# A change to a kernel

A Trainium2 kernel in raw Bass. Each change is traced through the code before it is run; then its result is given, and at the end why.

## The inputs

From the reference program:

~~~python
kernel_name = 'mk_early_fusion_d1_tok_img2048_r4_8fb439'
~~~

The reference program's inputs, by name, type and shape:

~~~text
x: float32 [8, 256, 64, 2]
txt: float32 [8, 77, 512]
L0_tok_log_dt: float32 [256]
L0_tok_B_ri: float32 [256, 64, 2]
L0_tok_inv_A_real: float32 [256, 64]
L0_tok_A_imag: float32 [256, 64]
L0_attn_w_qkv: float32 [512, 1536]
L0_attn_w_out: float32 [512, 512]
L0_attn_decay_param: float32 [16]
L0_ffn_w1: float32 [2048, 512]
L0_ffn_b1: float32 [2048]
L0_ffn_gamma: float32 [2048]
L0_ffn_beta: float32 [2048]
L0_ffn_w2: float32 [512, 2048]
L0_ffn_b2: float32 [512]
~~~

## The kernel

This version passes the check below. Parts that the changes do not touch are left out, as marked.

~~~python
import concourse.bass as bass
from concourse import mybir
from contextlib import ExitStack
P = 128
BATCH = 8
N_ROWS = 256
N_STATE = 64
TXT = 77
D = 512
SEQ = N_ROWS + TXT
HEADS = 16
FF = 2048
STEP_T = P // BATCH
TILES = -(-SEQ // STEP_T)
SEQ_PAD = TILES * STEP_T
ROW_TILES = N_ROWS // STEP_T
LAST_T = SEQ - (TILES - 1) * STEP_T
PAIRS = N_ROWS // 2
TP = STEP_T // 2
LO = 64
HI = D // LO
DC = D // P
FC = FF // P
FG = FF // 512
LN_EPS = 1e-5
QUANT_EPS = 1e-5
DEN_EPS = 1e-6
ROUND = 12582912.0
def early_fusion_kernel(nc, x, txt, log_dt, B_ri, inv_A_real, A_imag, w_qkv, w_out, decay_param,
# ... lines 30 to 35 left out
    MULT, ADD, SUB, MAX, MIN = ALU.mult, ALU.add, ALU.subtract, ALU.max, ALU.min
    tokens = nc.dram_tensor("token_rows", (BATCH, SEQ_PAD, D), f32, kind="Internal").ap()
    ctx = ExitStack()
    with ctx:
        def sb(name, shape, dt=f32):
            return ctx.enter_context(nc.sbuf_tensor(name, shape, dt))
        def sem(name):
            return ctx.enter_context(nc.semaphore(name))
        wqkv_sb = sb("wqkv_sb", [P, DC, 3 * D])
        wout_sb = sb("wout_sb", [P, DC, D])
# ... lines 46 to 52 stand in the diff
        coef = sb("coef", [P, 2, PAIRS, BATCH])
        low = sb("low", [P, 2, TP, LO])
        high = sb("high", [P, 2, TP, P])
        kprod = sb("kprod", [P, 2, TP * LO])
        kst = sb("kst", [P, TP * LO])
        h_sb = sb("h_sb", [P, 2, D])
        xn = sb("xn", [P, D])
        xT = sb("xT", [P, DC, P])
        attn_work = sb("attn_work", [P, 4 * 2 * D])
        eqk = attn_work[:, 0:2 * D].rearrange("p (a n) -> p a n", a=2)
        rqk = attn_work[:, 2 * D:4 * D].rearrange("p (a n) -> p a n", a=2)
# ... lines 64 to 88 stand in the diff
        par = high[:, :, :, :].rearrange("p a b c -> p (a b) c")
        p_ia, p_im, p_zp, p_zi, p_1m, p_1p, p_den, p_u, p_v, p_ar, p_ai, p_gr, p_gi = (
# ... lines 91 to 94 left out
        round_up, round_down, neg_half = col(0), col(1), col(2)
        mean1, rstd1, ve1 = col(4, 2), col(6), col(7)
        mean2, rstd2, ve2 = col(8, 2), col(10), col(11)
        mean3, rstd3, ve3 = col(12, 2), col(14), col(15)
        am2, ra2, sc2, am3, ra3, sc3, inv3 = (col(16 + i) for i in range(7))
        r1 = col(23)
        amx2, amx3 = col(24), col(25)
        w_abs, w_mean, w_scale = col(26, 2), col(28, 2), col(30, 2)
        hdt, ldt, ddt = col(32, 2), col(34, 2), col(36, 2)
        dec = col(40, DC)
        dec_e = col(44, DC)
# ... lines 106 to 112 stand in the diff
        par_in = sem("par_in"); x_in = sem("x_in"); wqkv_in = sem("wqkv_in"); wout_in = sem("wout_in")
        w1_in = sem("w1_in"); w2_in = sem("w2_in"); bc_in = sem("bc_in"); txt_in = sem("txt_in")
        dec_in = sem("dec_in"); zero_in = sem("zero_in"); b2_in = sem("b2_in")
        const_done = sem("const_done"); bias_done = sem("bias_done"); dA_out = sem("dA_out"); gp_const = sem("gp_const")
        par_exp = sem("par_exp"); dec_exp = sem("dec_exp")
        ct_ready = sem("ct_ready"); planes_T = sem("planes_T"); planes_out = sem("planes_out")
        tables_ready = sem("tables_ready"); dve_chain = sem("dve_chain"); dec_ready = sem("dec_ready")
        high_clear = sem("high_clear")
        w_abs_done = sem("w_abs_done"); w_sum_done = sem("w_sum_done"); w_ternary = sem("w_ternary")
        wT_done = sem("wT_done"); wT_out = sem("wT_out"); scan_clear = sem("scan_clear")
        low_prod = sem("low_prod"); k_operands = sem("k_operands"); k_mm = sem("k_mm")
        kst_ready = sem("kst_ready"); k_stored = sem("k_stored")
        h_in = sem("h_in"); st1 = sem("st1"); mv1 = sem("mv1"); ve1_ready = sem("ve1_ready")
        rstd1_ready = sem("rstd1_ready")
        xn_ready = sem("xn_ready"); xn_T = sem("xn_T"); xT_ready = sem("xT_ready")
        qkv_done = sem("qkv_done"); exps_ready = sem("exps_ready"); phi_ready = sem("phi_ready")
# ... lines 129 to 134 stand in the diff
        ra2_ready = sem("ra2_ready"); sc2_ready = sem("sc2_ready"); z1_ready = sem("z1_ready")
        z1_T = sem("z1_T"); xqT_ready = sem("xqT_ready"); h1b_ready = sem("h1b_ready")
        ff1_done = sem("ff1_done"); gpre_ready = sem("gpre_ready"); gelu_ready = sem("gelu_ready")
        st3 = sem("st3"); mv3 = sem("mv3"); ve3_ready = sem("ve3_ready"); rstd3_ready = sem("rstd3_ready")
        yg_ready = sem("yg_ready"); y_ready = sem("y_ready"); amx3_ready = sem("amx3_ready")
# ... lines 140 to 146 stand in the diff
        def wait_apart(eng, semaphore, value):
            if not is_static(value):
                eng.to_reg(value)
            eng.wait_ge(const_done, 1)
            eng.wait_ge(semaphore, value)
        def wait_reuse(eng, semaphore, value):
            if not is_static(value) or value > 0:
                eng.wait_ge(semaphore, value)
        def all_steps(eng, step):
# ... lines 156 to 158 left out
                step(i * 2, 0, True)
                step(i * 2 + 1, 1, True)
# ... lines 161 to 167 stand in the diff
        def has(s, ahead):
            return not is_static(s) or 0 <= s + ahead < TILES
        @block.sync
        def _(sp):
            sp.dma_start(ldt, log_dt.rearrange("(q r) -> q r", r=2)).then_inc(par_in, 16)
            sp.dma_start(p_ia, inv_A_real.rearrange("(q r) n -> q (r n)", r=2)).then_inc(par_in, 16)
            sp.dma_start(p_im, A_imag.rearrange("(q r) n -> q (r n)", r=2)).then_inc(par_in, 16)
            sp.dma_start(b_raw, B_ri.rearrange("(q r) n z -> q (r n z)", r=2)).then_inc(par_in, 16)
            sp.dma_start(x_raw, x.rearrange("c (q r) n z -> q c (r n z)", r=2)).then_inc(x_in, 16)
# ... lines 177 to 193 left out
            def load_h(t, half):
                sp.dma_start(h_sb[:, half, :],
                             tokens[:, bass.ds(t * STEP_T, STEP_T), :].rearrange("c t f -> c t f")
                             ).then_inc(h_in, 16)
            def store_rows(t):
                sp.wait_ge(kst_ready, t + 1)
                for r in range(2):
                    for c in range(BATCH):
                        src = kst[r * 64 + c * HI:r * 64 + (c + 1) * HI, :].rearrange("a (q b) -> a q b", b=LO)
                        dst = tokens[c, bass.ds(t * STEP_T + r, TP, step=2), :] if is_static(t) else \
                            tokens[c, bass.ds(t * STEP_T, STEP_T), :].rearrange("(q r) l -> r q l", r=2)[r]
                        if is_static(t):
                            dst = tokens[c, t * STEP_T:(t + 1) * STEP_T, :].rearrange(
# ... lines 207 to 235 stand in the diff
            sp.wait_ge(wT_out, FC)
            sp.dma_start(b2_bc, b2.rearrange("(a n) -> a n", a=1).to_broadcast([P, D])).then_inc(b2_in, 16)
            sp.wait_ge(wT_out, 2 * FC)
            for dst, src in ((b1_bc, b1), (gamma_bc, gamma), (beta_bc, beta)):
                sp.dma_start(dst, src.rearrange("(a n) -> a n", a=1).to_broadcast([P, FF])).then_inc(bc_in, 16)
            sp.wait_ge(txt_in, 16)
            sp.wait_ge(zero_in, 16 * BATCH)
            all_steps(sp, step)
            sp.wait_ge(out_stored, 16 * (TILES - 1 + BATCH))
        @block.gpsimd
        def _(pool):
            nc.gpsimd.memset(kst[:, :], 0.0).then_inc(gp_const, 1)
            nc.gpsimd.memset(ident[:, :], 0.0).then_inc(gp_const, 1)
            nc.gpsimd.memset(neg_half, -0.5).then_inc(gp_const, 1)
# ... lines 250 to 255 stand in the diff
                    q = slice(q0, q0 + TP)
                else:
                    q = bass.ds(q0, TP)
                def lo(r):
                    return tab[:, r, 0, q, :].unsqueeze(2).to_broadcast([P, TP, 8, 8])
                def mid(r):
                    return tab[:, r, 1, q, :].unsqueeze(3).to_broadcast([P, TP, 8, 8])
# ... lines 263 to 279 left out
            def coefs(t):
                q0 = t * TP
                q = slice(q0, q0 + TP) if is_static(t) else bass.ds(q0, TP)
                def co(r):
                    return coef[:, r, q, :].unsqueeze(3).to_broadcast([P, TP, 8, 8])
                def top(r):
                    return tab[:, r, 2, q, :].unsqueeze(2).to_broadcast([P, TP, 8, 8])
                prod = [kprod[:, i, :].rearrange("p (q j i) -> p q j i", j=8, i=8) for i in range(2)]
                n = 14 * t
                for r, (a0, b0, a1, b1_, op) in enumerate(
                        ((co(0), top(0), co(1), top(1), ADD), (co(1), top(0), co(0), top(1), SUB))):
                    wait_apart(pool, low_prod, n + 6 + 4 * r)
                    nc.gpsimd.tensor_tensor(prod[0], a0, b0, MULT).then_inc(low_prod, 1)
                    nc.gpsimd.tensor_tensor(prod[1], a1, b1_, MULT).then_inc(low_prod, 1)
                    pool.wait_ge(low_prod, n + 6 + 4 * r + 2)
                    for e in range(2):
                        ins = nc.gpsimd.tensor_tensor(
                            high[64 * e:64 * e + 64, r, :, 64 * e:64 * e + 64],
                            kprod[64 * e:64 * e + 64, 0, :].rearrange("p (q j) -> p q j", q=TP),
                            kprod[64 * e:64 * e + 64, 1, :].rearrange("p (q j) -> p q j", q=TP), op)
                        ins.then_inc(low_prod, 1)
                pool.wait_ge(low_prod, n + 14)
                nc.gpsimd.sem_inc(k_operands, 1)
            def rstd(t, ve, ve_sem, dst, dst_sem):
                pool.wait_ge(ve_sem, t + 1)
                nc.gpsimd.tensor_tensor(dst, ve, neg_half, ALU.pow).then_inc(dst_sem, 1)
# ... lines 306 to 317 stand in the diff
                    if is_static(s):
# ... lines 319 to 324 stand in the diff
            pool.wait_ge(high_clear, 1)
            pool.wait_ge(tables_ready, 1)
            for t in (0, 1):
                powers(t)
                coefs(t)
# ... lines 330 to 333 left out
        def _(act):
# ... lines 335 to 348 left out
            def w_evacuate(i0, dst):
                for i in range(i0, i0 + FC):
                    act.wait_ge(wT_done, i + 1)
                    nc.scalar.activation(dst(i - i0), ps_f[i % 2][:, :].rearrange("p (a n) -> p a n", a=4),
                                         ACT.Identity, bias=round_down).then_inc(wT_out, 1)
            def rows_out(t):
                act.wait_ge(k_mm, t + 1)
                if not is_static(t) or t > 0:
                    act.wait_ge(k_stored, t * (16 * N_KDMA))
                else:
# ... lines 359 to 398 stand in the diff
                                         ACT.Identity, bias=round_down).then_inc(xqT_ready, 1)
            w_sum(w1_raw, w1_in, w1T[:, :, :].rearrange("p a n -> p (a n)"), 0)
            rows_out(0)
            rows_out(1)
            w_evacuate(0, lambda f: w1T[:, :, f * P:(f + 1) * P])
            step(-2, 0, True)
            w_sum(w2_raw, w2_in, w2T[:, :, :].rearrange("p a n -> p (a n)"), 1)
            w_evacuate(FC, lambda i: w2T[:, 4 * (i % 4):4 * (i % 4) + 4, (i // 4) * P:(i // 4 + 1) * P])
            step(-1, 1, True)
            all_steps(act, step)
        @block.vector
        def _(dve):
            count = [0]
            def link(ins):
                count[0] += 1
                ins.then_inc(dve_chain, 1)
                dve.wait_ge(dve_chain, count[0])
# ... lines 416 to 425 stand in the diff
            def halves(plane):
                return plane.rearrange("p (r n) -> p r n", r=2)
            hdt_b = hdt.unsqueeze(2).to_broadcast([P, 2, N_STATE])
            link(V.tensor_tensor(halves(p_zp), halves(p_zp), hdt_b, MULT))
            link(V.tensor_tensor(halves(p_zi), halves(p_im), hdt_b, MULT))
            link(V.tensor_scalar(p_1m, p_zp, -1.0, 1.0, MULT, ADD))
            link(V.tensor_scalar(p_1p, p_zp, 1.0, None, ADD))
# ... lines 433 to 454 left out
            u = [prep[:, i, 0:1024].rearrange("p (c n) -> p c n", c=BATCH) for i in range(2)]
            link(V.tensor_tensor(u[0], cz[:, 0], gr_b, MULT))
            link(V.tensor_tensor(u[1], cz[:, 1], gi_b, MULT))
            link(V.tensor_tensor(ct[:, 0], u[0], u[1], SUB))
            link(V.tensor_tensor(u[0], cz[:, 0], gi_b, MULT))
            link(V.tensor_tensor(u[1], cz[:, 1], gr_b, MULT))
            V.scalar_tensor_tensor(ct[:, 1], u[0], -1.0, u[1], MULT, SUB).then_inc(ct_ready, 1)
            dve.wait_ge(planes_T, 1)
# ... lines 463 to 469 stand in the diff
                    dve.wait_ge(planes_out, 4)
                V.tensor_tensor(prep[:, 0, 0:P], r0, r0, MULT)
                V.tensor_tensor(prep[:, 1, 0:P], i0, i0, MULT)
                link(V.scalar_tensor_tensor(i1, r0, 2.0, i0, MULT, MULT))
                link(V.tensor_tensor(r1_, prep[:, 0, 0:P], prep[:, 1, 0:P], SUB))
# ... lines 475 to 482 left out
            for k in (1, 2):
# ... lines 484 to 492 left out
                ins = V.tensor_tensor(tab[:, 1, :, :, n:2 * n], w[0], w[1], ADD)
# ... lines 494 to 505 left out
            def ternary(raw, i):
# ... lines 507 to 509 left out
                for j in range(4):
                    part = raw[:, 2048 * j:2048 * (j + 1)]
# ... lines 512 to 521 left out
            def norm1_apply(t, half):
                dve.wait_ge(rstd1_ready, t + 1)
                if not is_static(t) or t > 0:
                    dve.wait_ge(xn_T, t)
                V.tensor_scalar(xn[:, :], h_sb[:, half, :], mean1[:, 0:1], rstd1, SUB, MULT
                                ).then_inc(xn_ready, 1)
            def feature_maps(t):
                for n, i in enumerate((1, 0)):
                    dve.wait_ge(exps_ready, 4 * t + 2 * n + 2)
                    V.scalar_tensor_tensor(kx[:, 1, :] if i else eqk[:, 0, :], eqk[:, i, :], 1.0, rqk[:, i, :],
                                           MIN, ADD).then_inc(phi_ready, 1)
                dve.wait_ge(phi_ready, 2 * t + 1)
                V.tensor_tensor(kx[:, 0, :], kx[:, 1, :], ps_v[:, :], MULT).then_inc(kv_ready, 1)
                state = scan.rearrange("p a (k c t) -> p a k c t", k=DC, c=BATCH)
                first = kx.rearrange("p a (k c t) -> p a k c t", k=DC, c=BATCH)
# ... lines 537 to 548 stand in the diff
                    V.tensor_tensor_scan(scan[:, a, :], decay_pattern[:, :], kx[:, a, :], 0.0, MULT, ADD
                                         ).then_inc(scanned, 1)
                dve.wait_ge(phi_ready, 2 * t + 2)
                dve.wait_ge(scanned, 2 * t + 1)
# ... lines 553 to 568 stand in the diff
                dve.wait_ge(h1_ready, t + 1)
                V.bn_stats(stats2, h1[:, half, :]).then_inc(st2, 1)
# ... lines 571 to 573 left out
                V.tensor_scalar(ve2, mean2[:, 1:2], LN_EPS, None, ADD).then_inc(ve2_ready, 1)
            def quantise1(t, half):
# ... lines 576 to 580 left out
                V.tensor_reduce(amx2, xc, AX.X, MAX, apply_absolute_value=True).then_inc(amx2_ready, 1)
                dve.wait_ge(amx2_ready, t + 1)
                V.tensor_scalar(am2, amx2, QUANT_EPS, None, MAX).then_inc(am2_ready, 1)
                dve.wait_ge(am2_ready, t + 1)
                V.reciprocal(ra2, am2).then_inc(ra2_ready, 1)
                V.tensor_scalar(r1, am2, w_mean[:, 0:1], 1.0 / 127.0, MULT, MULT).then_inc(r1_ready, 1)
                dve.wait_ge(ra2_ready, t + 1)
# ... lines 588 to 611 stand in the diff
                dve.wait_ge(y_ready, t + 1)
                V.tensor_reduce(amx3, y, AX.X, MAX, apply_absolute_value=True).then_inc(amx3_ready, 1)
                dve.wait_ge(amx3_ready, t + 1)
# ... lines 615 to 652 stand in the diff
            dve.wait_ge(wT_out, 2 * FC)
            step(-1, 1, True)
            dve.wait_ge(bc_in, 48)
            dve.wait_ge(b2_in, 16)
            all_steps(dve, step)
        @block.tensor
        def _(pe):
            def T(dst, src):
                return nc.tensor.transpose(dst, src, ident[:, :])
            pe.wait_ge(const_done, 1)
            pe.wait_ge(ct_ready, 1)
            T(ps_t[:, 0:P], p_ar)
            T(ps_t[:, P:2 * P], p_ai).then_inc(planes_T, 1)
            for bank, r, c0 in ((ps_q, 0, 0), (ps_k, 0, 4), (ps_v, 1, 0), (ps_f0, 1, 4)):
                for c in range(4):
                    ins = T(bank[:, c * P:(c + 1) * P], ct[:, r, c0 + c, :])
# ... lines 669 to 675 stand in the diff
                    pe.wait_ge(w_ternary, 4 * i + order(n)[0] + 1)
                    if FC * i + n >= 2:
                        pe.wait_ge(wT_out, FC * i + n - 1)
                    for a in range(4):
                        ins = T(ps_f[n % 2][:, a * P:(a + 1) * P], raw[:, order(n)[1 + a]:order(n)[1 + a] + P])
                    ins.then_inc(wT_done, 1)
            def rows_mm(t):
                pe.wait_ge(k_operands, t + 1)
                if not is_static(t) or t > 0:
                    pe.wait_ge(kst_ready, t)
                for q in range(TP):
                    for r in range(2):
# ... lines 688 to 703 stand in the diff
                                                   wqkv_sb[:, k, w0 + f * P:w0 + (f + 1) * P], xT[:, k, :],
# ... lines 705 to 765 stand in the diff
                        pe.wait_ge(xT_ready, s + 3)
                    for k in range(DC):
                        ins = T(ps_t[:, k * P:(k + 1) * P], xc[:, k * P:(k + 1) * P])
                    ins.then_inc(z1_T, 1)
            pe.wait_ge(planes_out, 4)
            pe.wait_ge(dA_out, 1)
            w_total(0)
# ... lines 773 to 778 stand in the diff
            w_total(1)
            w_transpose(1, w2_raw, lambda n: (n // 4, *((n // 4) * FF + (4 * (n % 4) + a) * P for a in range(4))))
# ... lines 781 to 804 left out
~~~

## The check

Each version is built for the chip and then run in the instruction-level simulator with its race detector on. The run must end, and the outputs must be finite and agree with the reference within bounds. A version can fail by a data race, a semaphore race, a deadlock, NaN or inf, wrong values, a read of memory that it has not written, or a refusal by the build. The simulator fills memory that was never written with NaN and refuses most reads of bytes that still belong to an earlier tile.

## Change 1, to the kernel above

~~~diff
--- before.py
+++ after.py
@@ -46,7 +46,9 @@
         w1T = sb("w1T", [P, DC, FF], bf16)
         w2T = sb("w2T", [P, FC, D], bf16)
         ident = sb("ident", [P, P])
-        head_ones = sb("head_ones", [P, P])
+        ones = sb("ones", [P, P])
+        head_sum = sb("head_sum", [P, DC, HEADS])
+        head_spread = sb("head_spread", [HEADS, D])
         decay_pattern = sb("decay_pattern", [P, D])
         small = sb("small", [P, 96])
         tab = sb("tab", [P, 2, 3, PAIRS, 8])
@@ -64,25 +66,24 @@
         kx = attn_work[:, 4 * D:6 * D].rearrange("p (a n) -> p a n", a=2)
         scan = attn_work[:, 6 * D:8 * D].rearrange("p (a n) -> p a n", a=2)
         squares = attn_work[:, 0:2 * 9 * P].rearrange("p (r l n) -> p r l n", r=2, l=9)
-        outT = sb("outT", [P, D])
-        ones = outT[:, 0:P]
+        den_inv = rqk[0:HEADS, 1, 0:P]
         arena = sb("arena", [P, 2, FC * D])
         w1_raw = arena[:, 0, :]
         w2_raw = arena[:, 1, :]
-        g = arena[:, 0, 0:FF]
-        y = arena[:, 0, FF:2 * FF]
-        z3 = arena[:, 0, 2 * FF:3 * FF]
-        yqT = arena[:, 0, 3 * FF:3 * FF + FF // 2].bitcast(bf16).rearrange("p (f n) -> p f n", f=FC)
+        ff = [arena[:, 0, 0:FF], arena[:, 0, FF:2 * FF]]
+        yqT = arena[:, 0, 2 * FF:2 * FF + FF // 2].bitcast(bf16).rearrange("p (f n) -> p f n", f=FC)
+        FREE = 2 * FF + FF // 2
+        b2_bc = arena[:, 0, FREE:FREE + D]
+        xqT = arena[:, 0, FREE + D:FREE + D + D // 2].bitcast(bf16).rearrange("p (f n) -> p f n", f=DC)
+        outT = arena[:, 0, FREE + 2 * D:FREE + 3 * D]
         b1_bc = arena[:, 1, 0:FF]
         gamma_bc = arena[:, 1, FF:2 * FF]
         beta_bc = arena[:, 1, 2 * FF:3 * FF]
         LATE = 3 * FF
-        b2_bc = arena[:, 0, 3 * FF + FF // 2:3 * FF + FF // 2 + D]
         h1 = arena[:, 1, LATE:LATE + 2 * D].rearrange("p (a n) -> p a n", a=2)
         xc = arena[:, 1, LATE + 2 * D:LATE + 3 * D]
         out_sb = arena[:, 1, LATE + 3 * D:LATE + 4 * D]
-        xqT = arena[:, 0, 3 * FF + FF // 2 + D:3 * FF + FF // 2 + D + D // 2].bitcast(bf16).rearrange(
-            "p (f n) -> p f n", f=DC)
+        carry = arena[:, 0, FREE + 3 * D:FREE + 3 * D + 64].rearrange("p (a k c) -> p a k c", a=2, k=DC)
         x_raw = arena[:, 1, 0:2048].rearrange("p (c n) -> p c n", c=BATCH)
         prep = arena[:, 1, 2048:2048 + 3072].rearrange("p (a n) -> p a n", a=2)
         ct = arena[:, 1, 5120:5120 + 2048].rearrange("p (r c n) -> p r c n", r=2, c=BATCH)
@@ -106,7 +107,6 @@
         stats1 = col(48, 6)
         stats2 = col(54, 6)
         stats3 = col(60, 24)
-        carry = sb("carry", [P, 2, DC, BATCH])
         banks = [ctx.enter_context(nc.psum_tensor(f"bank{i}", [P, 512], f32)) for i in range(8)]
         ps_t, ps_q, ps_k, ps_v, ps_f0, ps_f1, ps_o, ps_s = banks
         ps_f = [ps_f0, ps_f1]
@@ -129,6 +129,7 @@
         kv_ready = sem("kv_ready"); carry_ready = sem("carry_ready"); carried = sem("carried")
         scanned = sem("scanned"); qs_ready = sem("qs_ready"); num_ready = sem("num_ready")
         den_done = sem("den_done"); den_clipped = sem("den_clipped"); dinv_ready = sem("dinv_ready")
+        spread_done = sem("spread_done")
         outT_ready = sem("outT_ready"); wout_done = sem("wout_done"); h1_ready = sem("h1_ready")
         st2 = sem("st2"); mv2 = sem("mv2"); ve2_ready = sem("ve2_ready"); rstd2_ready = sem("rstd2_ready")
         xc_ready = sem("xc_ready"); amx2_ready = sem("amx2_ready"); am2_ready = sem("am2_ready")
@@ -140,7 +141,7 @@
         am3_ready = sem("am3_ready"); ra3_ready = sem("ra3_ready"); sc3_ready = sem("sc3_ready")
         z3_ready = sem("z3_ready"); z3_T = sem("z3_T"); yqT_ready = sem("yqT_ready")
         ff2_done = sem("ff2_done"); out_ready = sem("out_ready"); out_stored = sem("out_stored")
-        r1_ready = sem("r1_ready")
+        r1_ready = sem("r1_ready"); inv3_ready = sem("inv3_ready")
         N_KDMA = 16
         K_LEAD = 4
         block = ctx.enter_context(nc.Block())
@@ -161,7 +162,7 @@
             with eng.Fori(6, 9) as i:
                 step(i * 2, 0, False)
                 step(i * 2 + 1, 1, False)
-            for s in (18, 19, 20):
+            for s in range(18, TILES + 1):
                 step(s, s % 2, False)
         def is_static(v):
             return isinstance(v, int)
@@ -207,29 +208,35 @@
                                 "(q r) l -> r q l", r=2)[r]
                         sp.dma_start(dst.rearrange("q (a b) -> a q b", b=LO), src).then_inc(k_stored, 16)
             def step(s, half, rows):
-                if not is_static(s):
-                    stored = sp.snap((s + 3) * (16 * N_KDMA))
-                    summed = sp.snap(s + 1)
-                    sp.wait_ge(const_done, 1)
-                if has(s, 2):
-                    if not is_static(s) or s >= 0:
-                        sp.wait_ge(h1_ready, s + 1 if is_static(s) else summed)
-                    if rows:
-                        sp.wait_ge(k_stored, stored if not is_static(s) else (s + 3) * (16 * N_KDMA))
-                    else:
-                        sp.wait_ge(k_stored, ROW_TILES * 16 * N_KDMA)
-                    load_h(s + 2, half)
-                if rows:
-                    store_rows(s + K_LEAD)
-                if not is_static(s) or s >= 0:
-                    sp.wait_ge(out_ready, s + 1)
-                    if not is_static(s) or s < TILES - 1:
-                        sp.dma_start(out[:, bass.ds(s * STEP_T, STEP_T), :], out_sb).then_inc(out_stored, 16)
+                if has(s, 3):
+                    stored = (s + 4) * (16 * N_KDMA) if rows else ROW_TILES * 16 * N_KDMA
+                    summed = s + 2
+                    loaded = (s + 3) * 16
+                    if not is_static(s):
+                        stored = sp.snap(stored) if rows else stored
+                        summed = sp.snap(summed)
+                        loaded = sp.snap(loaded)
+                if has(s, -1):
+                    sp.wait_ge(out_ready, s)
+                    if not is_static(s) or s < TILES:
+                        sp.dma_start(out[:, bass.ds((s - 1) * STEP_T, STEP_T), :], out_sb
+                                     ).then_inc(out_stored, 16)
                     else:
                         for c in range(BATCH):
                             sp.dma_start(out[c, (TILES - 1) * STEP_T:SEQ, :],
                                          out_sb[c * STEP_T:c * STEP_T + LAST_T, :]).then_inc(out_stored, 16)
+                if has(s, 3):
+                    sp.wait_ge(const_done, 1)
+                    if not is_static(s) or s >= -1:
+                        sp.wait_ge(h1_ready, summed)
+                    sp.wait_ge(h_in, loaded)
+                    sp.wait_ge(k_stored, stored)
+                    load_h(s + 3, 1 - half)
+                if rows:
+                    store_rows(s + K_LEAD)
             store_rows(0)
+            sp.wait_ge(k_stored, 16 * N_KDMA)
+            load_h(0, 0)
             store_rows(1)
             step(-2, 0, True)
             step(-1, 1, True)
@@ -250,6 +257,20 @@
             pool.wait_ge(gp_const, 3)
             nc.gpsimd.affine_select(out=ident[:, :], in_=ident[:, :], compare_op=ALU.not_equal, fill=1.0,
                                     base=0, pattern=[[-1, P]], channel_multiplier=1).then_inc(const_done, 1)
+            nc.gpsimd.memset(head_sum[:, :, :], 1.0).then_inc(gp_const, 1)
+            nc.gpsimd.memset(head_spread[:, :], 1.0).then_inc(gp_const, 1)
+            pool.wait_ge(gp_const, 5)
+            nc.gpsimd.affine_select(out=head_sum[:, :, :], in_=head_sum[:, :, :], compare_op=ALU.is_ge, fill=0.0,
+                                    base=0, pattern=[[P, DC], [-32, HEADS]], channel_multiplier=1
+                                    ).then_inc(gp_const, 1)
+            nc.gpsimd.affine_select(out=head_spread[:, :], in_=head_spread[:, :], compare_op=ALU.is_ge, fill=0.0,
+                                    base=0, pattern=[[1, D]], channel_multiplier=-32).then_inc(gp_const, 1)
+            pool.wait_ge(gp_const, 7)
+            nc.gpsimd.affine_select(out=head_sum[:, :, :], in_=head_sum[:, :, :], compare_op=ALU.is_ge, fill=0.0,
+                                    base=31, pattern=[[-P, DC], [32, HEADS]], channel_multiplier=-1
+                                    ).then_inc(gp_const, 1)
+            nc.gpsimd.affine_select(out=head_spread[:, :], in_=head_spread[:, :], compare_op=ALU.is_ge, fill=0.0,
+                                    base=31, pattern=[[-1, D]], channel_multiplier=32).then_inc(gp_const, 1)
             def powers(t):
                 q0 = t * TP
                 if is_static(t):
@@ -306,12 +327,10 @@
             def step(s, half, rows):
                 if has(s, 2):
                     rstd(s + 2, ve1, ve1_ready, rstd1, rstd1_ready)
-                if rows and not (is_static(s) and False):
+                if rows:
                     powers(s + K_LEAD)
-                if not is_static(s) or s >= 0:
+                if has(s, 0):
                     rstd(s, ve3, ve3_ready, rstd3, rstd3_ready)
-                if rows:
-                    coefs(s + K_LEAD)
                 if has(s, 1):
                     rstd(s + 1, ve2, ve2_ready, rstd2, rstd2_ready)
                     pool.wait_ge(xc_ready, s + 2)
@@ -319,6 +338,8 @@
                         pool.wait_ge(b2_in, 16)
                     nc.gpsimd.tensor_tensor(h1[:, 1 - half, :], h1[:, 1 - half, :], b2_bc, ADD
                                             ).then_inc(h1b_ready, 1)
+                if rows:
+                    coefs(s + K_LEAD)
             pool.wait_ge(ct_ready, 1)
             pool.wait_ge(planes_T, 1)
             nc.gpsimd.memset(high[:, :, :, :], 0.0).then_inc(high_clear, 1)
@@ -359,40 +380,40 @@
                     act.wait_ge(zero_in, 16 * BATCH)
                 nc.scalar.activation(kst[:, :], ps_s[:, :], ACT.Copy).then_inc(kst_ready, 1)
             def step(s, half, rows):
-                ff = not is_static(s) or s >= 0
-                if has(s, 1):
-                    t = s + 1
-                    act.wait_ge(qkv_done, 3 * t + 3)
-                    if not is_static(s) or s >= 0:
-                        act.wait_ge(outT_ready, t)
-                    for i, src in ((1, ps_k), (0, ps_q)):
-                        nc.scalar.activation(eqk[:, i, :], src[:, :], ACT.Exp).then_inc(exps_ready, 1)
-                        nc.scalar.activation(rqk[:, i, :], src[:, :], ACT.Relu).then_inc(exps_ready, 1)
-                if ff:
+                if has(s, -1):
+                    t = s - 1
+                    wait_reuse(act, ff2_done, t)
                     for j in range(FG):
-                        act.wait_ge(gpre_ready, 4 * s + j + 1)
-                        nc.scalar.activation(g[:, 512 * j:512 * j + 512], g[:, 512 * j:512 * j + 512],
-                                             ACT.Gelu).then_inc(gelu_ready, 1)
+                        act.wait_ge(z3_T, 4 * t + j + 1)
+                        nc.scalar.activation(yqT[:, 4 * j:4 * j + 4, :],
+                                             ps_f[j % 2][:, :].rearrange("p (a n) -> p a n", a=4),
+                                             ACT.Identity, bias=round_down).then_inc(yqT_ready, 1)
                 if has(s, 2):
                     t = s + 2
                     act.wait_ge(xn_T, t + 1)
-                    if not is_static(s) or t > 0:
-                        act.wait_ge(qkv_done, 3 * t)
+                    wait_reuse(act, qkv_done, 3 * t)
                     nc.scalar.activation(xT[:, :, :], ps_t[:, :].rearrange("p (a n) -> p a n", a=DC),
                                          ACT.Copy).then_inc(xT_ready, 1)
+                if has(s, 0):
+                    for j in range(FG):
+                        act.wait_ge(gpre_ready, 4 * s + j + 1)
+                        part = ff[half][:, 512 * j:512 * j + 512]
+                        nc.scalar.activation(part, part, ACT.Gelu).then_inc(gelu_ready, 1)
+                if has(s, 2):
+                    t = s + 2
+                    wait_reuse(act, outT_ready, t)
+                    for n, (i, src) in enumerate(((1, ps_k), (0, ps_q))):
+                        act.wait_ge(qkv_done, 3 * t + 1 + n)
+                        nc.scalar.activation(eqk[:, i, :], src[:, :], ACT.Exp).then_inc(exps_ready, 1)
+                        nc.scalar.activation(rqk[:, i, :], src[:, :], ACT.Relu).then_inc(exps_ready, 1)
+                if has(s, 0):
+                    act.wait_ge(sc3_ready, s + 1)
+                    for j in range(FG):
+                        part = ff[half][:, 512 * j:512 * j + 512]
+                        nc.scalar.activation(part, part, ACT.Identity, bias=round_up, scale=sc3
+                                             ).then_inc(z3_ready, 1)
                 if rows:
                     rows_out(s + K_LEAD)
-                if ff:
-                    act.wait_ge(sc3_ready, s + 1)
-                    for j in range(FG):
-                        nc.scalar.activation(z3[:, 512 * j:512 * j + 512], y[:, 512 * j:512 * j + 512],
-                                             ACT.Identity, bias=round_up, scale=sc3).then_inc(z3_ready, 1)
-                    wait_reuse(act, ff2_done, s)
-                    for j in range(FG):
-                        act.wait_ge(z3_T, 4 * s + j + 1)
-                        nc.scalar.activation(yqT[:, 4 * j:4 * j + 4, :],
-                                             ps_f[j % 2][:, :].rearrange("p (a n) -> p a n", a=4),
-                                             ACT.Identity, bias=round_down).then_inc(yqT_ready, 1)
                 if has(s, 1):
                     act.wait_ge(z1_T, s + 2)
                     nc.scalar.activation(xqT, ps_t[:, :].rearrange("p (a n) -> p a n", a=DC),
@@ -416,10 +437,7 @@
             V = nc.vector
             link(V.memset(round_up, ROUND))
             V.memset(round_down, -ROUND).then_inc(bias_done, 1)
-            link(V.memset(ones, 1.0))
-            link(V.memset(head_ones[:, :], 0.0))
-            for j in range(4):
-                V.memset(head_ones[32 * j:32 * j + 32, 32 * j:32 * j + 32], 1.0)
+            link(V.memset(ones[:, :], 1.0))
             dve.wait_ge(par_in, 64)
             dve.wait_ge(par_exp, 2)
             link(V.tensor_scalar(hdt, ddt, 0.5, None, MULT))
@@ -463,7 +481,6 @@
             V.tensor_copy(squares[:, :, 0, :], ps_t[:, 0:2 * P].rearrange("p (r n) -> p r n", r=2)
                           ).then_inc(dA_out, 1)
             dve.wait_ge(dA_out, 1)
-            link(V.memset(carry[:, :, :, :], 0.0))
             for i in range(8):
                 r0, i0, r1_, i1 = squares[:, 0, i], squares[:, 1, i], squares[:, 0, i + 1], squares[:, 1, i + 1]
                 if i == 0:
@@ -537,12 +554,12 @@
                 if not is_static(t) or t > 0:
                     dve.wait_ge(scanned, 2 * t)
                 for a in range(2):
-                    V.tensor_tensor(carry[:, a, :, :], state[:, a, :, :, STEP_T - 1],
+                    V.tensor_tensor(carry[:, a], state[:, a, :, :, STEP_T - 1],
                                     dec.unsqueeze(2).to_broadcast([P, DC, BATCH]), MULT).then_inc(carry_ready, 1)
                 dve.wait_ge(kv_ready, t + 1)
                 for a in range(2):
                     dve.wait_ge(carry_ready, 2 * t + 1 + a)
-                    V.tensor_tensor(first[:, a, :, :, 0], first[:, a, :, :, 0], carry[:, a, :, :], ADD
+                    V.tensor_tensor(first[:, a, :, :, 0], first[:, a, :, :, 0], carry[:, a], ADD
                                     ).then_inc(carried, 1)
                 for a in (1, 0):
                     dve.wait_ge(carried, 2 * t + 2)
@@ -553,16 +570,16 @@
                 V.tensor_tensor(rqk[:, 0, :], eqk[:, 0, :], scan[:, 1, :], MULT).then_inc(qs_ready, 1)
                 dve.wait_ge(scanned, 2 * t + 2)
                 V.tensor_tensor(eqk[:, 0, :], eqk[:, 0, :], scan[:, 0, :], MULT).then_inc(num_ready, 1)
+            def invert(t):
+                dve.wait_ge(den_done, t + 1)
+                V.tensor_scalar(den_inv, ps_k[0:HEADS, 0:P], DEN_EPS, None, MAX).then_inc(den_clipped, 1)
+                dve.wait_ge(den_clipped, t + 1)
+                V.reciprocal(den_inv, den_inv).then_inc(dinv_ready, 1)
             def divide(t):
-                dve.wait_ge(den_done, t + 1)
-                V.tensor_scalar(rqk[:, 1, :], ps_k[:, :], DEN_EPS, None, MAX).then_inc(den_clipped, 1)
-                dve.wait_ge(den_clipped, t + 1)
-                V.reciprocal(rqk[:, 1, :], rqk[:, 1, :]).then_inc(dinv_ready, 1)
-                dve.wait_ge(dinv_ready, t + 1)
+                dve.wait_ge(spread_done, t + 1)
                 dve.wait_ge(num_ready, t + 1)
-                if not is_static(t) or t > 0:
-                    dve.wait_ge(wout_done, t)
-                V.tensor_tensor(outT[:, :], eqk[:, 0, :], rqk[:, 1, :], MULT).then_inc(outT_ready, 1)
+                wait_reuse(dve, wout_done, t)
+                V.tensor_tensor(outT[:, :], eqk[:, 0, :], ps_q[:, :], MULT).then_inc(outT_ready, 1)
             def residual1(t, half):
                 dve.wait_ge(wout_done, t + 1)
                 V.tensor_tensor(h1[:, half, :], h_sb[:, half, :], ps_o[:, :], ADD).then_inc(h1_ready, 1)
@@ -588,24 +605,25 @@
                 V.tensor_scalar(sc2, ra2, 127.0, None, MULT).then_inc(sc2_ready, 1)
                 dve.wait_ge(sc2_ready, t + 1)
                 V.tensor_scalar(xc, xc, sc2, ROUND, MULT, ADD).then_inc(z1_ready, 1)
-            def bias1(t):
-                if is_static(t) or True:
-                    dve.wait_ge(r1_ready, t + 1)
+            def bias1(t, half):
+                dve.wait_ge(r1_ready, t + 1)
+                wait_reuse(dve, z3_T, 4 * (t - 1))
                 for j in range(FG):
                     dve.wait_ge(ff1_done, 4 * t + j + 1)
-                    V.scalar_tensor_tensor(g[:, 512 * j:512 * j + 512], ps_f[j % 2][:, :], r1,
+                    V.scalar_tensor_tensor(ff[half][:, 512 * j:512 * j + 512], ps_f[j % 2][:, :], r1,
                                            b1_bc[:, 512 * j:512 * j + 512], MULT, ADD).then_inc(gpre_ready, 1)
-            def norm3(t):
+            def norm3(t, half):
                 for j in range(FG):
                     dve.wait_ge(gelu_ready, 4 * t + j + 1)
-                    V.bn_stats(stats3[:, 6 * j:6 * j + 6], g[:, 512 * j:512 * j + 512]).then_inc(st3, 1)
+                    V.bn_stats(stats3[:, 6 * j:6 * j + 6], ff[half][:, 512 * j:512 * j + 512]).then_inc(st3, 1)
                 wait_apart(dve, st3, 4 * t + 4)
                 V.bn_aggr(mean3, stats3).then_inc(mv3, 1)
                 dve.wait_ge(mv3, t + 1)
                 V.tensor_scalar(ve3, mean3[:, 1:2], LN_EPS, None, ADD).then_inc(ve3_ready, 1)
-                wait_reuse(dve, z3_ready, 4 * t)
-                V.scalar_tensor_tensor(y, g, mean3[:, 0:1], gamma_bc, SUB, MULT).then_inc(yg_ready, 1)
-            def quantise3(t):
+                V.scalar_tensor_tensor(ff[half], ff[half], mean3[:, 0:1], gamma_bc, SUB, MULT
+                                       ).then_inc(yg_ready, 1)
+            def quantise3(t, half):
+                y = ff[half]
                 dve.wait_ge(rstd3_ready, t + 1)
                 dve.wait_ge(yg_ready, t + 1)
                 V.scalar_tensor_tensor(y, y, rstd3, beta_bc, MULT, ADD).then_inc(y_ready, 1)
@@ -615,38 +633,40 @@
                 V.tensor_scalar(am3, amx3, QUANT_EPS, None, MAX).then_inc(am3_ready, 1)
                 dve.wait_ge(am3_ready, t + 1)
                 V.reciprocal(ra3, am3).then_inc(ra3_ready, 1)
-                V.tensor_scalar(inv3, am3, w_mean[:, 1:2], 1.0 / 127.0, MULT, MULT)
+                V.tensor_scalar(inv3, am3, w_mean[:, 1:2], 1.0 / 127.0, MULT, MULT).then_inc(inv3_ready, 1)
                 dve.wait_ge(ra3_ready, t + 1)
+                wait_reuse(dve, z3_ready, 4 * t)
                 V.tensor_scalar(sc3, ra3, 127.0, None, MULT).then_inc(sc3_ready, 1)
             def residual2(t, half):
                 dve.wait_ge(ff2_done, t + 1)
-                dve.wait_ge(sc3_ready, t + 1)
+                dve.wait_ge(inv3_ready, t + 1)
                 dve.wait_ge(h1b_ready, t + 1)
                 wait_reuse(dve, out_stored, 16 * t)
                 V.scalar_tensor_tensor(out_sb, ps_o[:, :], inv3, h1[:, half, :], MULT, ADD
                                        ).then_inc(out_ready, 1)
             def step(s, half, rows):
-                ff = not is_static(s) or s >= 0
-                if has(s, 1):
-                    feature_maps(s + 1)
-                if ff:
-                    bias1(s)
                 if has(s, 2):
                     norm1(s + 2, half)
                 if has(s, 1):
-                    divide(s + 1)
+                    feature_maps(s + 1)
                 if has(s, 2):
                     norm1_apply(s + 2, half)
-                if ff:
-                    norm3(s)
+                if has(s, 1):
+                    invert(s + 1)
+                if has(s, 0):
+                    bias1(s, half)
+                if has(s, 1):
+                    divide(s + 1)
+                if has(s, -1):
+                    residual2(s - 1, 1 - half)
+                if has(s, 0):
+                    norm3(s, half)
                 if has(s, 1):
                     residual1(s + 1, 1 - half)
-                if ff:
-                    quantise3(s)
+                if has(s, 0):
+                    quantise3(s, half)
                 if has(s, 1):
                     quantise1(s + 1, 1 - half)
-                if ff:
-                    residual2(s, half)
             ternary(w1_raw, 0)
             step(-2, 0, True)
             ternary(w2_raw, 1)
@@ -669,7 +689,7 @@
                 ins.then_inc(planes_T, 1)
             def w_total(i):
                 pe.wait_ge(w_abs_done, i + 1)
-                nc.tensor.matmul(ps_t[:, 0:1], ones, w_abs[:, i:i + 1], start=True, stop=True
+                nc.tensor.matmul(ps_t[:, 0:1], ones[:, :], w_abs[:, i:i + 1], start=True, stop=True
                                  ).then_inc(w_sum_done, 1)
             def w_transpose(i, raw, order):
                 for n in range(FC):
@@ -688,16 +708,18 @@
                         ins = nc.tensor.matmul(ps_s[:, q * LO:(q + 1) * LO], high[:, r, q, :], low[:, r, q, :],
                                                start=(r == 0), stop=(r == 1))
                 ins.then_inc(k_mm, 1)
-            def project(t):
+            def project(t, parts):
                 pe.wait_ge(xT_ready, t + 1)
-                for bank, w0 in ((ps_k, D), (ps_q, 0), (ps_v, 2 * D)):
-                    if not is_static(t) or t > 0:
-                        if bank is ps_k:
-                            pe.wait_ge(den_clipped, t)
-                        elif bank is ps_q:
-                            pe.wait_ge(exps_ready, 4 * t)
-                        else:
-                            pe.wait_ge(kv_ready, t)
+                for part, n in parts:
+                    if part == "k":
+                        bank, w0 = ps_k, D
+                        wait_reuse(pe, den_clipped, t)
+                    elif part == "q":
+                        bank, w0 = ps_q, 0
+                        wait_reuse(pe, outT_ready, t)
+                    else:
+                        bank, w0 = ps_v, 2 * D
+                        wait_reuse(pe, kv_ready, t)
                     for f in range(DC):
                         for k in range(DC):
                             ins = nc.tensor.matmul(bank[:, f * P:(f + 1) * P],
@@ -705,61 +727,71 @@
                                                    start=(k == 0), stop=(k == DC - 1))
                     ins.then_inc(qkv_done, 1)
             def step(s, half, rows):
-                ff = not is_static(s) or s >= 0
-                if ff:
+                if has(s, -1):
+                    t = s - 1
+                    for j in range(FG):
+                        pe.wait_ge(z3_ready, 4 * t + j + 1)
+                        if j < 2:
+                            pe.wait_ge(gpre_ready, 4 * t + 3 + j)
+                        else:
+                            pe.wait_ge(yqT_ready, 4 * t + j - 1)
+                        for a in range(4):
+                            f = 4 * j + a
+                            ins = T(ps_f[j % 2][:, a * P:(a + 1) * P], ff[1 - half][:, f * P:(f + 1) * P])
+                        ins.then_inc(z3_T, 1)
+                    pe.wait_ge(h1_ready, s + 1 if has(s, 0) else s)
+                    for f in range(FC):
+                        if f % 4 == 0:
+                            pe.wait_ge(yqT_ready, 4 * t + f // 4 + 1)
+                        ins = nc.tensor.matmul(ps_o[:, :], yqT[:, f, :], w2T[:, f, :],
+                                               start=(f == 0), stop=(f == FC - 1))
+                    ins.then_inc(ff2_done, 1)
+                if has(s, 1):
+                    pe.wait_ge(qs_ready, s + 2)
+                    pe.wait_ge(exps_ready, 4 * (s + 1) + 2)
+                    for k in range(DC):
+                        ins = nc.tensor.matmul(ps_k[0:HEADS, 0:P], head_sum[:, k, :], rqk[:, 0, k * P:(k + 1) * P],
+                                               start=(k == 0), stop=(k == DC - 1))
+                    ins.then_inc(den_done, 1)
+                if has(s, 2):
+                    pe.wait_ge(xn_ready, s + 3)
+                    if has(s, 0):
+                        pe.wait_ge(xqT_ready, s + 1)
+                    for k in range(DC):
+                        ins = T(ps_t[:, k * P:(k + 1) * P], xn[:, k * P:(k + 1) * P])
+                    ins.then_inc(xn_T, 1)
+                if has(s, 0):
                     pe.wait_ge(xqT_ready, s + 1)
-                    wait_reuse(pe, yqT_ready, 4 * s)
                     for j in range(FG):
                         if j >= 2:
                             pe.wait_ge(gpre_ready, 4 * s + j - 1)
+                        elif has(s, -1):
+                            pe.wait_ge(yqT_ready, 4 * s - 1 + j)
                         for k in range(DC):
                             ins = nc.tensor.matmul(ps_f[j % 2][:, :], xqT[:, k, :],
                                                    w1T[:, k, 512 * j:512 * j + 512],
                                                    start=(k == 0), stop=(k == DC - 1))
                         ins.then_inc(ff1_done, 1)
                 if has(s, 1):
-                    pe.wait_ge(qs_ready, s + 2)
-                    pe.wait_ge(exps_ready, 4 * (s + 1) + 2)
-                    nc.tensor.matmul(ps_k[:, :], head_ones[:, :], rqk[:, 0, :], start=True, stop=True
-                                     ).then_inc(den_done, 1)
-                if has(s, 2):
-                    pe.wait_ge(xn_ready, s + 3)
-                    if ff or (is_static(s) and s == -1 and False):
-                        pe.wait_ge(xqT_ready, s + 1)
+                    pe.wait_ge(dinv_ready, s + 2)
+                    pe.wait_ge(exps_ready, 4 * (s + 1) + 4)
                     for k in range(DC):
-                        ins = T(ps_t[:, k * P:(k + 1) * P], xn[:, k * P:(k + 1) * P])
-                    ins.then_inc(xn_T, 1)
-                if has(s, 1):
+                        ins = nc.tensor.matmul(ps_q[:, k * P:(k + 1) * P], head_spread[:, k * P:(k + 1) * P],
+                                               den_inv, start=True, stop=True)
+                    ins.then_inc(spread_done, 1)
+                    if has(s, 2):
+                        project(s + 2, (("k", 0),))
                     pe.wait_ge(outT_ready, s + 2)
-                    if ff:
-                        wait_reuse(pe, out_ready, s)
+                    if has(s, -1):
+                        pe.wait_ge(out_ready, s)
                     for k in range(DC):
                         ins = nc.tensor.matmul(ps_o[:, :], outT[:, k * P:(k + 1) * P], wout_sb[:, k, :],
                                                start=(k == 0), stop=(k == DC - 1))
                     ins.then_inc(wout_done, 1)
+                if has(s, 2):
+                    project(s + 2, (("q", 1), ("v", 2)) if has(s, 1) else (("k", 0), ("q", 1), ("v", 2)))
                 if rows:
                     rows_mm(s + K_LEAD)
-                if has(s, 2):
-                    project(s + 2)
-                if ff:
-                    for j in range(FG):
-                        pe.wait_ge(z3_ready, 4 * s + j + 1)
-                        if j < 2:
-                            pe.wait_ge(gpre_ready, 4 * s + 3 + j)
-                        else:
-                            pe.wait_ge(yqT_ready, 4 * s + j - 1)
-                        for a in range(4):
-                            f = 4 * j + a
-                            ins = T(ps_f[j % 2][:, a * P:(a + 1) * P], z3[:, f * P:(f + 1) * P])
-                        ins.then_inc(z3_T, 1)
-                    if has(s, 1):
-                        pe.wait_ge(h1_ready, s + 2)
-                    for f in range(FC):
-                        if f % 4 == 0:
-                            pe.wait_ge(yqT_ready, 4 * s + f // 4 + 1)
-                        ins = nc.tensor.matmul(ps_o[:, :], yqT[:, f, :], w2T[:, f, :],
-                                               start=(f == 0), stop=(f == FC - 1))
-                    ins.then_inc(ff2_done, 1)
                 if has(s, 1):
                     pe.wait_ge(z1_ready, s + 2)
                     if has(s, 2):
@@ -773,6 +805,7 @@
             rows_mm(0)
             rows_mm(1)
             w_transpose(0, w1_raw, lambda n: (n // 4, *(n * D + a * P for a in range(4))))
+            pe.wait_ge(gp_const, 9)
             pe.wait_ge(wqkv_in, 16)
             pe.wait_ge(wout_in, 16)
             step(-2, 0, True)
~~~

### Trace

1. Hunks in order.
   - `head_ones` goes; `ones`, `head_sum`, `head_spread` arrive.
   - `outT`, `carry`, `b2_bc` and `xqT` move or shift in `arena[:, 0]`; `g`, `y`, `z3` become two in-place buffers `ff[half]`; `den_inv` aliases `rqk[0:16, 1, 0:128]`.
   - The separate `carry` allocation goes.
   - Semaphores `spread_done` and `inv3_ready` are new.
   - `all_steps` runs to s = 21.
   - SP `step` loads h three ahead, stores output one step late, and preloads h(0).
   - Pool builds the head masks (`gp_const` to 9), and `coefs(s + K_LEAD)` moves to the end of `step`.
   - ACT `step` is reordered: yqT(s-1), xT, gelu, exps(s+2), z3, rows, xqT.
   - DVE drops the `carry` and `head_ones` memsets, splits `invert` from `divide`, and delays `residual2`.
   - PE sums heads into `ps_k[0:16, 0:128]`, spreads into `ps_q`, splits `project`, delays z3/ff2 by a step, and waits `gp_const` 9.

2. Arena 0 offsets: ff 0..4096, yqT to FREE = 5120, b2_bc 5120..5632, xqT 5632..5888, outT 6144..6656, carry 6656..6720, of 8192. There is no overlap among them, but `w1_raw` covers all of it. DVE first writes outT and carry in step(-1), behind `dve.wait_ge(wT_out, 2 * FC)`. ACT increments that after reading the transposes, so PE has finished with w1_raw. The b2 DMA waits `wT_out, FC`. Closed.

3. Does carry need its memset? The first access in `feature_maps(0)` is a write, `V.tensor_tensor(carry[:, a], state[..., STEP_T - 1], ...)`, and `scan` sits at attn_work 3072..4096, outside squares (0..2304). The clearing of scan is in left-out lines that the diff does not touch. Carry itself is written before it is read.

4. Masks: `head_sum` keeps p + 128k - 32h in 0..31; `head_spread` keeps d - 32h in 0..31. Two memsets bring gp_const from 3 to 5, two selects to 7, two more to 9, with waits at 5 and 7. PE waits for 9 before step(-2). The matmul shapes are [128,16] by [128,128] into [16,128], then [16,128] by [16,128] into [128,128]. Each output fits one bank. The four spread groups use disjoint columns and accumulate nothing across groups, so `start=True` clearing bits is harmless by the Trainium skill's PSUM page.

5. Is `ps_k` overwritten early? den(s+1) waits `exps_ready, 4 * (s + 1) + 2`, which is the two ACT reads of k. project k(s+2) waits `den_clipped` s+2, the clip of tile s+1. For `ps_q`, the spread waits exps 4(s+1)+4 and project q waits `outT_ready`. ACT overwrites `rqk` only after `outT_ready` t, which follows the spread's read of den_inv. These orders hold.

6. `ps_o`: at s = 1, ff2(0) waits h1_ready 2, then wout(2) waits out_ready 1. At s = 21 ff2(20) waits h1_ready 21. These match the residual reads. `ps_f`: ff1 at s = 5 waits yqT_ready 19 and 20, the last two evacuations of tile 4. `ff[half]`: bias1(t) waits z3_T 4(t-1), the transposes of tile t-2. All agree.

7. The waits over the start-up steps need to be run across engines, since coefs moved. Pool at s = -2: rstd1(0), powers(2), `has(-2, 1)` false, coefs(2). `k_operands` reaches 3, counting coefs(0) and coefs(1) ahead.

8. SP: store_rows(0), wait k_stored 256, load_h(0), store_rows(1). step(-2) waits h_in 16 and k_stored 512, loads h(1), then store_rows(2) waits kst_ready 3. Tile 2's operands exist, PE reaches rows_mm(2) after project(0), and ACT evacuates after exps(0). This proceeds.

9. SP step(-1): waits h1_ready 1, h_in 32, k_stored 768, loads h(2), then `store_rows(3)`. The h1_ready wait can be met: DVE step(-1) needs h(1), already loaded, and residual1(0) needs wout(0), which PE issues in step(-1) before any rows_mm(3).

10. store_rows(3) starts with `sp.wait_ge(kst_ready, t + 1)`, that is 4. The fourth increment is ACT rows_out(3), which waits `k_mm` 4. That is PE rows_mm(3), which waits `pe.wait_ge(k_operands, t + 1)` = 4. The fourth `k_operands` increment is at the end of Pool's `coefs(3)`.

11. Where is coefs(3) on Pool? It belongs to step(-1), now after the `has(s, 1)` block. With s = -1 that block is taken: rstd2(0), `pool.wait_ge(xc_ready, s + 2)` = 1, then `if is_static(s): pool.wait_ge(b2_in, 16)`. Since -1 is static, Pool waits for b2 before coefs(3). The left-out Pool lines following `coefs(t)` hold the calls of step. The printed prelude makes only tiles 0 and 1, so t = 3 comes from step(-1) through `s + K_LEAD`.

12. Who increments `b2_in`? Only SP's `sp.dma_start(b2_bc, ...).then_inc(b2_in, 16)`, which stands after `step(-1, 1, True)` and `sp.wait_ge(wT_out, FC)`. SP is still inside step(-1), at store_rows(3). So the cycle is: SP needs kst_ready 4, ACT needs k_mm 4, PE needs k_operands 4, Pool needs b2_in 16, and SP issues that only after store_rows(3). In the kernel above, coefs preceded the b2 wait on Pool, so k_operands 4 came without b2.

13. Can another path break it? No other printed line increments b2_in, and tile 3 cannot get operands otherwise. Every wait in the cycle names a fixed count, so timing does not matter.

14. Remaining places, briefly: inv3 is read by residual2(t) before quantise3(t+1) rewrites it, and sc3 waits z3_ready 4t. `has` returns True for any dynamic s, so s = 0 must be static; the lines that would show this are left out.

15. Weighing: no race was found in the start-up portion, and the cycle in steps 10 to 12 is met on every schedule in step(-1), before any output is stored. The forecast is a deadlock: Pool waiting on b2_in, SP on kst_ready, with ACT and PE held on k_mm and k_operands.

Verdict before the run: it deadlocks (chance of passing: 3 in 100).

### Result

The version deadlocked.

~~~text
DeadlockException: Deadlock detected!
simulate(): machine quiescent with 6 timeline(s) still parked — deadlock:
  Core 0: ACT waits for PE, PE waits for PL, PL waits for SP, SP waits for ACT.
  The program has branches, so an instruction said to be still to come may never run.
  Core 0: ACT is stuck at I-1120 (EventSemaphore, just before kernel.py:381): k_mm (Sem132) is 3 and must be >= 4. PE I-3251 (Matmult, kernel.py:708) would add 1, but comes 16 instructions after I-3235, where PE is stuck; 4 more instructions would add to it.
  Core 0: PE is stuck at I-3235 (EventSemaphore, just before kernel.py:708): k_operands (Sem131) is 3 and must be >= 4. PL I-659 (EventSemaphore, just before kernel.py:326) would add 1, but comes 11 instructions after I-643, where PL is stuck; 4 more instructions would add to it.
  Core 0: PL is stuck at I-643 (TensorTensor, kernel.py:339): b2_in (Sem110) is 0 and must be >= 16. SP I-157 (DMACopy, kernel.py:244) would add 16, but comes 16 instructions after I-140, where SP is stuck.
  Core 0: SP is stuck at I-140 (DMACopy, kernel.py:209): kst_ready (Sem133) is 3 and must be >= 4. ACT I-1121 (Activation, kernel.py:381) would add 1, but comes 1 instruction after I-1120, where ACT is stuck; 4 more instructions would add to it.
  Core 0: DVE is stuck at I-1813 (EventSemaphore, just before kernel.py:534): bc_in (Sem106) is 0 and must be >= 48. SP I-159 (DMACopy, kernel.py:247) would add 16, but comes 17 instructions after I-140, where SP is stuck; 2 more instructions would add to it.
~~~

## Trying a fix

Steps 10 to 12 hold: `k_operands` is 3 of 4, `k_mm` 3 of 4, `kst_ready` 3 of 4 and `b2_in` 0 of 16. Issuing the b2 DMA before SP's `step(-1)` breaks the ring and keeps the later `coefs`; `feature_maps` also lacks a `qkv_done` wait for `ps_v`.

~~~diff
--- before.py
+++ after.py
@@ -240,7 +240,7 @@
             store_rows(1)
             step(-2, 0, True)
-            step(-1, 1, True)
             sp.wait_ge(wT_out, FC)
             sp.dma_start(b2_bc, b2.rearrange("(a n) -> a n", a=1).to_broadcast([P, D])).then_inc(b2_in, 16)
+            step(-1, 1, True)
             sp.wait_ge(wT_out, 2 * FC)
             for dst, src in ((b1_bc, b1), (gamma_bc, gamma), (beta_bc, beta)):
@@ -549,4 +549,5 @@
                                            MIN, ADD).then_inc(phi_ready, 1)
                 dve.wait_ge(phi_ready, 2 * t + 1)
+                dve.wait_ge(qkv_done, 3 * t + 3)
                 V.tensor_tensor(kx[:, 0, :], kx[:, 1, :], ps_v[:, :], MULT).then_inc(kv_ready, 1)
                 state = scan.rearrange("p a (k c t) -> p a k c t", k=DC, c=BATCH)
~~~

ACT reaches `wT_out` FC before its `step(-2)`, so SP's earlier wait is met and still protects `w1_raw`. ACT's exps used to wait for `qkv_done` 3t+3; now they wait only for k and q, leaving DVE's `ps_v` read open from tile 2. The added wait closes that, and PE projects v one step earlier, so it adds no cycle. The dynamic loops and left-out lines remain the risk. Chance of passing: 82 in 100.

The patched version passed the check.

The run confirms that the reordered DMA breaks the wait cycle and that the added wait brings no new one; the patched version was not run on a chip. The patch cures the deadlock and keeps the later `coefs`. No run tested the `qkv_done` wait alone, so the `ps_v` race is read from the code, not proven, and "from tile 2" rests partly on `norm1`'s body, which is not printed.

## Why change 1 failed

An engine's program order counts as an edge in a wait cycle: a DMA issued after a blocked call cannot release the engine that the call depends on. The rule comes from the code and the message. SP had the same order in the earlier passing kernel; Pool running `coefs` before the `b2_in` wait protected it. The kept `wT_out` wait still guards `w1_raw` under `b2_bc`.

A chip would hang too: the Trainium skill's hang-debugging page lists unsatisfiable semaphore waits as a cause.

The trace in hindsight. The forecast of a deadlock was right, and steps 10 to 12 decided it. Step 11 takes the calls of Pool's `step` from left-out lines; PL stuck at I-643 supports that.

Step 5 examined only `ps_k` and `ps_q`. In change 1 ACT waits `3 * t + 1 + n`, at most 3t+2, so no printed wait in `feature_maps` orders DVE's read of `ps_v` after the v projection. That is a likely race, not run to a report. The patched version adds the wait, and its pass does not show what would happen without it.

The pass agrees with the later `ps_o` and `ps_f` orders of step 6, which the deadlocked run never reached.

To carry over. When work is moved behind a wait on one engine, follow that wait to the instruction that increments it, and check that the incrementing engine does not first need the moved work's result, through every engine between. Here that meant `coefs` moved behind the `b2_in` wait.
